# Attention softmax denominators: two-level summation of probability tiles on GpSimd and VectorE, with the row-sum matmuls regrouped per four rounds

A Trainium2 kernel in raw Bass, reviewed for correctness before it was run.

## The reference

~~~python
import numpy as np
import jax
import jax.numpy as jnp
def _softmax(x, axis=-1):
    return jax.nn.softmax(x, axis=axis)
def _gelu(x):
    return jax.nn.gelu(x, approximate=True)
def _silu(x):
    return jax.nn.silu(x)
def _sigmoid(x):
    return jax.nn.sigmoid(x)
def _layernorm(x, axis=-1, eps=1e-05):
    m = jnp.mean(x, axis=axis, keepdims=True)
    v = jnp.var(x, axis=axis, keepdims=True)
    return (x - m) / jnp.sqrt(v + eps)
def _scatter_add(tgt, idx, src, axis=0):
    return tgt.at[idx].add(src)
def _segment_sum(src, seg, n):
    return jax.ops.segment_sum(src, seg, n)
kernel_name = 'mk_prb_d1_jaxref_r4_09bffb'
def setup_inputs(seed: int=0):
    np.random.seed(seed)
    _w = jnp.asarray
    def _L0_attn_setup():
        import jax, jax.numpy as jnp
        import numpy as np
        import math
        N_EMBD = 512
        N_HEADS = 16
        HEAD_DIM = N_EMBD // N_HEADS
        CTX = 512
        def alibi_bias(seq_len: int, n_heads: int) -> jnp.ndarray:
            i = jnp.arange(seq_len)[:, None]
            j = jnp.arange(seq_len)[None, :]
            pos = jnp.where(j <= i, (j - i).astype(jnp.float32), 0.0)
            slopes = 2.0 ** (-8.0 / jnp.arange(1, n_heads + 1, dtype=jnp.float32))
            return slopes[:, None, None] * pos[None, :, :]
        def causal_mask(seq_len: int) -> jnp.ndarray:
            i = jnp.arange(seq_len)[:, None]
            j = jnp.arange(seq_len)[None, :]
            return jnp.where(j > i, -jnp.inf, 0.0).astype(jnp.float32)
        key = jax.random.key(seed)
        k_x, k_qkv, k_o = jax.random.split(key, 3)
        scale = 1.0 / math.sqrt(N_EMBD)
        x = jax.random.normal(k_x, (2, CTX, N_EMBD), dtype=jnp.float32)
        W_qkv = jax.random.normal(k_qkv, (N_EMBD, 3 * N_EMBD), dtype=jnp.float32) * scale
        W_o = jax.random.normal(k_o, (N_EMBD, N_EMBD), dtype=jnp.float32) * scale
        return {'x': x, 'W_qkv': W_qkv, 'W_o': W_o}
    _L0_attn_in = _L0_attn_setup()
    def _L0_ffn_setup():
        import jax, jax.numpy as jnp
        import numpy as np
        B, S, H, E = (4, 512, 512, 8)
        key = jax.random.key(seed)
        k_x, k_wg, k_w, k_b = jax.random.split(key, 4)
        x = jax.random.normal(k_x, (B, S, H), dtype=jnp.float32)
        wg = jax.random.normal(k_wg, (H, E), dtype=jnp.float32) * (1.0 / np.sqrt(H))
        W = jax.random.normal(k_w, (E, H, H), dtype=jnp.float32) * (1.0 / np.sqrt(H))
        b = jax.random.normal(k_b, (E, H), dtype=jnp.float32) * 0.01
        return {'x': x, 'wg': wg, 'W': W, 'b': b}
    _L0_ffn_in = _L0_ffn_setup()
    _d = {'L0_attn_x': _L0_attn_in['x'], 'L0_attn_W_qkv': _L0_attn_in['W_qkv'], 'L0_attn_W_o': _L0_attn_in['W_o'], 'L0_ffn_wg': _L0_ffn_in['wg'], 'L0_ffn_W': _L0_ffn_in['W'], 'L0_ffn_b': _L0_ffn_in['b']}
    _x0 = _d['L0_attn_x']
    _d['L0_attn_x'] = jax.random.normal(jax.random.fold_in(jax.random.key(seed), 1), (2, 2048, 512), dtype=_x0.dtype)
    del _x0
    return _d
def reference(L0_attn_x, L0_attn_W_qkv, L0_attn_W_o, L0_ffn_wg, L0_ffn_W, L0_ffn_b):
    def _L0_attn_ref(x, W_qkv, W_o):
        import jax, jax.numpy as jnp
        import numpy as np
        import math
        N_EMBD = 512
        N_HEADS = 16
        HEAD_DIM = N_EMBD // N_HEADS
        CTX = 512
        def alibi_bias(seq_len: int, n_heads: int) -> jnp.ndarray:
            i = jnp.arange(seq_len)[:, None]
            j = jnp.arange(seq_len)[None, :]
            pos = jnp.where(j <= i, (j - i).astype(jnp.float32), 0.0)
            slopes = 2.0 ** (-8.0 / jnp.arange(1, n_heads + 1, dtype=jnp.float32))
            return slopes[:, None, None] * pos[None, :, :]
        def causal_mask(seq_len: int) -> jnp.ndarray:
            i = jnp.arange(seq_len)[:, None]
            j = jnp.arange(seq_len)[None, :]
            return jnp.where(j > i, -jnp.inf, 0.0).astype(jnp.float32)
        bsz, seq_len, n_embd = x.shape
        qkv = jnp.einsum('bsd,de->bse', x, W_qkv)
        q, k, v = jnp.split(qkv, 3, axis=-1)
        def to_heads(t):
            return t.reshape(bsz, seq_len, N_HEADS, HEAD_DIM).transpose(0, 2, 1, 3)
        q, k, v = (to_heads(q), to_heads(k), to_heads(v))
        attn = jnp.einsum('bhqd,bhkd->bhqk', q, k) / math.sqrt(HEAD_DIM)
        attn = attn + alibi_bias(seq_len, N_HEADS)[None] + causal_mask(seq_len)[None, None]
        attn = jax.nn.softmax(attn, axis=-1)
        y = jnp.einsum('bhqk,bhkd->bhqd', attn, v)
        y = y.transpose(0, 2, 1, 3).reshape(bsz, seq_len, n_embd)
        return jnp.einsum('bsd,de->bse', y, W_o)
    def _L0_ffn_ref(x, wg, W, b):
        import jax, jax.numpy as jnp
        import numpy as np
        B, S, H, E = (4, 512, 512, 8)
        Bv, Sv, Hv = x.shape
        Ev = W.shape[0]
        xt = x.reshape(-1, Hv)
        logits = xt @ wg
        probs = jax.nn.softmax(logits, axis=-1)
        idx = jnp.argmax(probs, axis=-1)
        gate = jnp.take_along_axis(probs, idx[:, None], axis=1)
        onehot = jax.nn.one_hot(idx, Ev, dtype=x.dtype)
        expert_out = jnp.einsum('nh,eoh->neo', xt, W) + b[None, :, :]
        combine = onehot * gate
        out = jnp.einsum('ne,neo->no', combine, expert_out)
        return out.reshape(Bv, Sv, Hv)
    x = L0_attn_x
    xn = _layernorm(x, axis=-1)
    x = x + _L0_attn_ref(xn, L0_attn_W_qkv, L0_attn_W_o) + _L0_ffn_ref(xn, L0_ffn_wg, L0_ffn_W, L0_ffn_b)
    return x
_drawn_inputs = setup_inputs
def setup_inputs(seed=0):
    import zlib
    import numpy as np
    out = dict(_drawn_inputs(seed))
    spreads = {}
    factors = {'L0_ffn_b': 8.0}
    for name, (base, spread) in spreads.items():
        noise = np.random.default_rng([zlib.crc32(name.encode()), seed]).standard_normal(out[name].shape)
        drawn = base * np.exp(spread * noise) if base else spread * noise
        out[name] = jnp.asarray(drawn.astype(out[name].dtype))
    for name, factor in factors.items():
        out[name] = (out[name] * factor).astype(out[name].dtype)
    return out
~~~

## The kernel before

This version passed the check below.

Parts that the change does not touch are left out, as marked.

~~~python
from contextlib import ExitStack
import numpy as np
import concourse.bass as bass
from concourse import mybir
from concourse.alu_op_type import AluOpType as ALU
F32 = mybir.dt.float32
F32R = mybir.dt.float32r
BF16 = mybir.dt.bfloat16
I32 = mybir.dt.int32
ACT = mybir.ActivationFunctionType
AX = mybir.AxisListType
P = 128
B, S, D = 2, 2048, 512
H, DH = 16, 32
E = 8
N = B * S
CH = 512
NCH = N // CH
TPC = CH // P
NT = N // P
KC = D // P
HG = P // DH
G = B * H // HG
GB = H // HG
QT = S // P
QC = S // CH
SLOT_TILES = NT + E - 1
SLOTS = (SLOT_TILES + 1) * P
Y_BUFS = 2
EPS = 1e-5
NEG = -1e30
SCALE = float(np.float32(1.0) / np.sqrt(np.float32(DH)))
SLOPES = [float(np.float32(2.0) ** (np.float32(-8.0) / np.float32(i))) for i in range(1, H + 1)]
ROW_ALIBI = 3 * DH
ROW_MAX = ROW_ALIBI + 2
ROWS = ROW_MAX + 2
ROUNDS = [(c, jb) for c in range(QC) for jb in range(TPC * (c + 1))]
NR = len(ROUNDS)
MAX_UNITS = [(i, kc, hh) for i in range(QT) for kc in range(i // TPC + 1) for hh in range(HG)]
NMU = len(MAX_UNITS)
NSU = NR * HG
S_BANKS, M_BANKS, P_SLOTS = 3, 3, 4
PAIR_OF = {}
for _r, (_c, _jb) in enumerate(ROUNDS):
    if _jb < TPC * _c:
        PAIR_OF[_r] = len(PAIR_OF) // 2
NPAIR = len(PAIR_OF) // 2
PAIR_LAST = {p: r for r, p in PAIR_OF.items()}
LAST_ROUND = [max(r for r, (cc, _) in enumerate(ROUNDS) if cc == c) for c in range(QC)]
UNIT, FOLD, TURN, SPLIT = "unit", "fold", "turn", "split"
OF_CHUNK = [[u for u, (i, _, _) in enumerate(MAX_UNITS) if i // TPC == c] for c in range(QC)]
def spread(events, rounds):
    n = len(rounds)
    return {r: events[len(events) * k // n:len(events) * (k + 1) // n] for k, r in enumerate(rounds)}
def units_of(dg, *chunks):
    return [(dg, UNIT, u) for c in chunks for u in OF_CHUNK[c]]
def plan(parts, chains):
    out = [[] for _ in range(NR)]
    for part in parts:
        for r, events in part.items():
            out[r] += events
    for dg, c, r in chains:
        out[r] = [(dg, FOLD, c), *out[r], (dg, TURN, c)]
        out[r + 1] = [(dg, SPLIT, c), *out[r + 1]]
    return out
AHEAD = 9
RATE = NMU // NR
STREAM = units_of(1, *range(QC))
EARLY = STREAM[:RATE * (NR - AHEAD)]
LATE = [(0, UNIT, u) for _, _, u in STREAM[RATE * (NR - AHEAD):]]
PLAN_MID = plan([spread(LATE, range(0, AHEAD)), spread(EARLY, range(AHEAD, NR))],
                [(0, 3, AHEAD), (1, 0, AHEAD + 4), (1, 1, AHEAD + 12), (1, 2, AHEAD + 24)])
PLAN_LAST = plan([spread(LATE, range(0, AHEAD))], [(0, 3, AHEAD)])
PLAN_BEFORE = [units_of(0, 0) + [(0, FOLD, 0)] + units_of(0, 1)[:8] + [(0, TURN, 0), (0, SPLIT, 0)] + units_of(0, 1)[8:]]
PLAN_FIRST = plan([spread(units_of(0, 2), range(0, 9)), spread(units_of(0, 3), range(9, 20)),
                   spread(EARLY, range(20, NR))],
                  [(0, 1, 0), (0, 2, 9), (0, 3, 20), (1, 0, 23), (1, 1, 28), (1, 2, 36)])
def max_banks(this, before, ahead):
    mine = [e for events in this for e in events if e[1] in (UNIT, TURN)]
    theirs = [e for events in before for e in events if e[1] in (UNIT, TURN)]
    out = {}
    for k, e in enumerate(mine):
        bank = (len(mine) - 1 - k) % M_BANKS
        last = None
        if k >= M_BANKS:
            last = mine[k - M_BANKS]
# ... lines 87 to 89 left out
        out[e] = bank, last
    return out
BANKS_BEFORE = max_banks(PLAN_BEFORE, [], 0)
BANKS_FIRST = max_banks(PLAN_FIRST, PLAN_BEFORE, 0)
BANKS_MID = max_banks(PLAN_MID, PLAN_MID, 1)
BANKS_LAST = max_banks(PLAN_LAST, PLAN_MID, 1)
def plan_of(g, last):
    if last:
        return PLAN_LAST, BANKS_LAST
    if isinstance(g, int) and g == 0:
        return PLAN_FIRST, BANKS_FIRST
    return PLAN_MID, BANKS_MID
LEAVE_AT = {(LAST_ROUND[c] + 1) % NR: ((LAST_ROUND[c] + 1) // NR, c) for c in range(QC)}
QUARTERS = 4
INVERT_AT = {(LAST_ROUND[c] + 2 + k) % NR: ((LAST_ROUND[c] + 2 + k) // NR, c, k)
             for c in range(QC) for k in range(QUARTERS)}
Y_BEFORE_PAIR = {min([p for p in range(NPAIR) if PAIR_LAST[p] > (LAST_ROUND[c] + 2 + QUARTERS) % NR] or [NPAIR]):
                 ((LAST_ROUND[c] + 2 + QUARTERS) // NR, c) for c in range(QC)}
class Memory:
    pass
def wait_past(eng, sem, count):
    if not isinstance(count, int) or count > 0:
        eng.wait_ge(sem, count)
def earlier_user(u, ring, per_group):
    if u >= ring:
        return 0, u - ring
    return 1, max(v for v in range(per_group) if v % ring == u % ring)
def prenorm_alibi_attention_plus_top1_experts(nc, x, w_qkv, w_o, w_g, w_e, b_e, out):
    m = Memory()
    m.x, m.out = x.rearrange("b s d -> (b s) d"), out.rearrange("b s d -> (b s) d")
    m.w_qkv, m.w_o, m.w_g, m.w_e, m.b_e = w_qkv, w_o, w_g, w_e, b_e
    m.q_hi_d = nc.dram_tensor("q_hi_d", [G, P, S], F32).ap()
    m.q_lo_d = nc.dram_tensor("q_lo_d", [G, P, S], F32).ap()
    m.k_hi_d = nc.dram_tensor("k_hi_d", [G, P, S], F32).ap()
    m.k_lo_d = nc.dram_tensor("k_lo_d", [G, P, S], F32).ap()
    m.v_d = nc.dram_tensor("v_d", [N, D], F32).ap()
    m.xn_d = nc.dram_tensor("xn_d", [N, D], F32).ap()
    m.y_d = nc.dram_tensor("y_d", [G, P, S], F32).ap()
    m.slot_x_d = nc.dram_tensor("slot_x_d", [SLOTS, D], F32).ap()
    m.slot_y_d = nc.dram_tensor("slot_y_d", [SLOT_TILES * P, D], F32).ap()
    m.k_rows_d = nc.dram_tensor("k_rows_d", [4, H, S], F32).ap()
    m.q_rows_d = nc.dram_tensor("q_rows_d", [6, HG, S], F32).ap()
    with ExitStack() as held:
        def sb(name, shape, dt):
            return held.enter_context(nc.sbuf_tensor(name, shape, dt))
# ... lines 135 to 145 left out
        with ExitStack() as c:
            with nc.sbuf_tensor("w_nat", [P, 2, E, KC, D], F32) as m.w_nat:
                pass
            m.q_aug = c.enter_context(nc.sbuf_tensor("q_aug", [P, 2, HG, S], F32R))
            m.k_aug = c.enter_context(nc.sbuf_tensor("k_aug", [P, 2, HG, S], F32R))
            attend(nc, m)
            right = lambda n, s, d: held.enter_context(nc.sbuf_tensor(n, s, d, side="right"))
# ... lines 153 to 157 left out
def project_and_route(nc, m):
    NQK = 2 * D // P
    NG = NQK + TPC
    BANKS = 4
    AHEAD = 6
    NV = 12
    EIGHTS = P // H
    KEYS = S // EIGHTS
    ZEROED = 2
    with ExitStack() as c:
        sb = lambda n, s, d: c.enter_context(nc.sbuf_tensor(n, s, d))
        pb = lambda n, s, d: c.enter_context(nc.psum_tensor(n, s, d))
        sem = lambda n: c.enter_context(nc.semaphore(n))
# ... lines 171 to 268 left out
        with nc.Block() as block:
# ... lines 270 to 305 left out
            def _(pool):
# ... lines 307 to 327 left out
                nc.gpsimd.memset(ones_bf[:], 1.0).then_inc(made, 1)
                nc.gpsimd.iota(rank_i[:], [[-1, E]], base=E, channel_multiplier=0).then_inc(made, 1)
                nc.gpsimd.iota(full_i[:], [[P, NT]], base=0, channel_multiplier=0).then_inc(made, 1)
                nc.gpsimd.iota(tile_i[:], [[1, SLOT_TILES]], base=0, channel_multiplier=0).then_inc(made, 1)
                pool.wait_ge(made, 5)
                nc.gpsimd.affine_select(out=tri[:], in_=tri[:], compare_op=ALU.is_gt, fill=0.0, base=0,
# ... lines 334 to 340 left out
                for r in (2, 3, 4, 5):
                    pool.dma_start(q_row[r], zero_f[0:HG * EIGHTS, 0:KEYS]).then_inc(rows_stored, 16)
                nc.gpsimd.iota(key_i[:], [[1, KEYS]], base=0, channel_multiplier=KEYS).then_inc(tables, 1)
                nc.gpsimd.iota(rel_i[:], [[P, QT]], base=-P * (QT - TPC), channel_multiplier=1).then_inc(tables, 1)
                nc.gpsimd.iota(first_i[:], [[CH, QC], [0, TPC]], base=0, channel_multiplier=0).then_inc(tables, 1)
                pool.wait_ge(tables, 3)
                nc.gpsimd.tensor_copy(key_all[:], key_i[:]).then_inc(tables, 1)
# ... lines 348 to 350 left out
                pool.wait_ge(cols_loaded, 32)
                nc.gpsimd.tensor_scalar(key_f[:], key_all[:], passed_col[:, 0:1], None, ALU.subtract).then_inc(tables, 1)
                pool.wait_ge(tables, 7)
                nc.gpsimd.tensor_scalar(sk[:], key_f[:], slope_col[:, 0:1], None, ALU.mult).then_inc(tables, 1)
                pool.wait_ge(tables, 8)
                nc.gpsimd.tensor_copy(sk_hi[:], sk[:]).then_inc(tables, 1)
# ... lines 357 to 376 left out
            def _(dve):
                def norm(ch, i, half):
# ... lines 379 to 382 left out
                    dve.wait_ge(stats_done, (ch + 1) * TPC)
                    nc.vector.tensor_tensor(mean2[:], stats[:, :, 1], stats[:, :, 4], ALU.add).then_inc(var_done, 1)
                    nc.vector.tensor_tensor(diff[:], stats[:, :, 1], stats[:, :, 4], ALU.subtract).then_inc(var_done, 1)
                    nc.vector.tensor_tensor(spread[:], stats[:, :, 2], stats[:, :, 5], ALU.add).then_inc(var_done, 1)
                    dve.wait_ge(var_done, v + 3)
                    nc.vector.tensor_scalar(mean[:], mean2[:], 0.5, None, ALU.mult).then_inc(var_done, 1)
                    nc.vector.tensor_tensor(diff_sq[:], diff[:], diff[:], ALU.mult).then_inc(var_done, 1)
                    dve.wait_ge(var_done, v + 5)
                    nc.vector.tensor_scalar(between[:], diff_sq[:], 0.25, EPS, ALU.mult, ALU.add).then_inc(var_done, 1)
                    dve.wait_ge(var_done, v + 6)
                    nc.vector.scalar_tensor_tensor(var_eps[:], spread[:], 1.0 / D, between[:], ALU.mult,
                                                   ALU.add).then_inc(var_done, 1)
                    dve.wait_ge(root_done, ch + 1)
                    nc.vector.reciprocal(inv[:], root[:]).then_inc(var_done, 1)
# ... lines 397 to 400 left out
                    dve.wait_ge(var_done, v + 10)
                    nc.vector.tensor_scalar(factor[:], near_one[:], -0.5, 1.5, ALU.mult, ALU.add).then_inc(var_done, 1)
                    dve.wait_ge(var_done, v + 11)
                    nc.vector.tensor_tensor(rstd[:], inv[:], factor[:], ALU.mult).then_inc(var_done, 1)
# ... lines 405 to 432 left out
                def gates():
                    dve.wait_ge(exp_done, 1)
                    step(v.tensor_reduce(col[:], ex[:], AX.X, ALU.add))
                    step(v.reciprocal(rcp[:], col[:]))
# ... lines 437 to 513 left out
            def _(act):
# ... lines 515 to 521 left out
                def body(i, half, more):
# ... lines 523 to 528 left out
                    for e in range(NQK):
                        if e == AHEAD and more:
                            high_parts(ch + 1, 1 - half)
                        if not more and e == 3:
                            act.wait_ge(shifted, 1)
                            nc.scalar.activation(ex[:], lg[:], ACT.Exp).then_inc(exp_done, 1)
                        act.wait_ge(group_done, ch * NG + e + 1)
                        wait_past(act, hi_stored[e % BANKS], 16 * (ch * (NQK // BANKS) + e // BANKS))
                        nc.scalar.activation(st_hi[:, e % BANKS], group_ps[:, e % BANKS], ACT.Copy,
                                             scale=SCALE if e < NQK // 2 else 1.0).then_inc(copied, 1)
                    for a in range(TPC):
                        act.wait_ge(group_done, ch * NG + NQK + a + 1)
# ... lines 541 to 549 left out
            def _(pe):
# ... lines 551 to 558 left out
                def body(i, half, more):
# ... lines 560 to 567 left out
                    for n in range(NG):
# ... lines 569 to 575 left out
                        if n == NQK and not more:
                            pe.wait_ge(hot_ready, 1)
                            nc.tensor.matmul(rank_ps, tri[:], hot_bf[:], start=True, stop=True)
                            nc.tensor.matmul(total_ps, ones_bf[:], hot_bf[:], start=True, stop=True).then_inc(counted, 1)
                        if n == 0:
                            wait_past(pe, copied, ch * NG)
# ... lines 582 to 598 left out
def attend(nc, m):
    with ExitStack() as c:
        sb = lambda n, s, d: c.enter_context(nc.sbuf_tensor(n, s, d))
        pb = lambda n, s, d: c.enter_context(nc.psum_tensor(n, s, d))
        sem = lambda n: c.enter_context(nc.semaphore(n))
        q_aug, k_aug = m.q_aug, m.k_aug
        v_sb = sb("v_sb", [P, 2, QT, P], F32)
        probs = sb("probs_sb", [P, P_SLOTS, HG, CH], F32)
        pair_sum = sb("pair_sum", [P, 2, HG, CH], F32)
        bias = sb("bias", [P, 2, HG * QT], F32)
        part_max = sb("part_max", [P, QT * HG, QC], F32)
# ... lines 610 to 612 left out
        max_lo = sb("max_lo", [HG * TPC, 2, P], F32R)
        den_sb = sb("den_sb", [P, 2, CH], F32)
        y_sb = sb("y_sb", [P, 2, CH], F32)
        score_ps = pb("score_ps", [P, S_BANKS, CH], F32)
        max_ps = pb("max_ps", [P, M_BANKS, CH], F32)
        y_ps = pb("y_ps", [P, CH], F32)
        den_ps = pb("den_ps", [P, CH], F32)
        aug_loaded = [sem("aug_loaded0"), sem("aug_loaded1")]
        first_loaded = sem("first_loaded")
        v_loaded = [sem("v_loaded0"), sem("v_loaded1")]
        max_rows_loaded = [sem("max_rows_loaded0"), sem("max_rows_loaded1")]
        y_stored = [sem("y_stored0"), sem("y_stored1")]
        max_scored, max_taken = sem("max_scored"), sem("max_taken")
        max_blank, folded, neg_done, max_turned, max_hi_done, max_lo_done = (
            sem("max_blank"), sem("folded"), sem("neg_done"), sem("max_turned"), sem("max_hi_done"), sem("max_lo_done"))
        bias_ready, scored, exp_done, pv_done, pair_added, pair_used = (
            sem("bias_ready"), sem("scored"), sem("probs_ready"), sem("pv_done"), sem("pair_added"), sem("pair_used"))
        experts_loaded = sem("experts_loaded")
        accs_left, inverted, y_done = sem("accs_left"), sem("inverted"), sem("y_done")
        xn_loaded, slots_stored = [sem("xn_loaded0"), sem("xn_loaded1")], sem("slots_stored")
        AUG = 16 * 8
        MAX_ROWS = 16 * (1 + 2 * HG)
        def groups(eng, step):
            step(0, 0, True, False)
            step(1, 1, False, False)
            with eng.Fori(1, G // 2 - 1) as i:
                step(2 * i, 0, False, False)
                step(2 * i + 1, 1, False, False)
            step(G - 2, 0, False, False)
            step(G - 1, 1, False, True)
        def base(eng, g, per_group):
            if isinstance(g, int):
                return g * per_group
            r = eng.alloc_register(f"base{nc.next_id()}")
            eng.reg_mov(r, g * per_group)
            return eng.snap(r, min_val=2 * per_group, max_val=G * per_group)
        with nc.Block() as block:
            @block.sync
            def _(sp):
                def load_qk(g, half, here, loaded):
                    gb = g % GB
                    for part, (kk, qq) in enumerate(((m.k_hi_d, m.q_hi_d), (m.k_lo_d, m.q_hi_d), (m.k_hi_d, m.q_lo_d))):
                        rows = slice(part * DH, (part + 1) * DH)
                        for aug, d in ((k_aug, kk), (q_aug, qq)):
                            sp.dma_start(aug[rows, half, :, here].bitcast(F32),
                                         d[g].rearrange("(h d) n -> d h n", d=DH)[:, :, here]).then_inc(loaded, 16)
                    sp.dma_start(k_aug[ROW_ALIBI:ROWS, half, :, here].bitcast(F32),
                                 m.k_rows_d.rearrange("r (g h) n -> g r h n", h=HG)[gb][:, :, here]).then_inc(loaded, 16)
                    sp.dma_start(q_aug[ROW_ALIBI:ROWS, half, :, here].bitcast(F32), m.q_rows_d[0:4, :, here]).then_inc(loaded, 16)
                def load(g, half):
                    wait_past(sp, pv_done, (g - 1) * NR)
                    if isinstance(g, int) and g == 1:
                        sp.wait_ge(slots_stored, 16 * NT)
# ... lines 666 to 682 left out
                def y_out(g, cc):
                    sp.wait_ge(y_done, g * QC + cc + 1)
                    sp.dma_start(m.y_d[g, :, cc * CH:(cc + 1) * CH], y_sb[:, cc % 2]).then_inc(y_stored[cc % 2], 16)
                def step(g, half, first, last):
                    if first:
                        max_rows(0, 1, 0)
# ... lines 689 to 691 left out
                    else:
                        sp.wait_ge(pv_done, g * NR)
                        for e in range(E):
                            sp.dma_start(m.w_nat[:, 1 - e // (E // 2), e % (E // 2)], m.w_e[e].rearrange("(k p) n -> p k n", p=P)).then_inc(
# ... lines 696 to 726 left out
            def _(pool):
                def bias_of(g, half):
                    wait_past(pool, exp_done, (g - 1) * NSU)
                    nc.gpsimd.tensor_copy(bias[:, half], m.alibi_bias[:, bass.ts(g % GB, HG * QT)]).then_inc(bias_ready, 1)
                bias_of(0, 0)
                xn_t = m.xn_d.rearrange("(n p) d -> p n d", p=P)
                pool.wait_ge(aug_loaded[0], AUG)
                for k, buffer in enumerate((q_aug, k_aug)):
                    rows_sb = buffer[:, 1].bitcast(F32).rearrange("p h (n d) -> p (h n) d", d=D)
                    pool.dma_start(rows_sb, xn_t[:, k * NT // 2:(k + 1) * NT // 2]).then_inc(xn_loaded[k], 16)
                for k, buffer in enumerate((q_aug, k_aug)):
                    rows_sb = buffer[:, 1].bitcast(F32).rearrange("p h (n d) -> p (h n) d", d=D)
                    pool.wait_ge(xn_loaded[k], 16)
                    for n in range(NT // 2):
                        t = k * NT // 2 + n
                        pool.indirect_dma_start(
                            m.slot_x_d, bass.IndirectOffsetOnAxis(ap=m.slot[:, t:t + 1], axis=0),
                            rows_sb[:, n], None).then_inc(slots_stored, 16)
                def normalise(g, cc):
                    n = g * QC + cc
                    pool.wait_ge(inverted, (n + 1) * QUARTERS)
                    nc.gpsimd.tensor_tensor(y_sb[:, cc % 2], y_sb[:, cc % 2], den_sb[:, cc % 2], ALU.mult).then_inc(y_done, 1)
                def step(g, half, first, last):
                    if not last:
                        bias_of(g + 1, 1 - half)
                    exps, used = base(pool, g, NSU), base(pool, g, NPAIR)
                    for p in range(NPAIR + 1):
                        if p in Y_BEFORE_PAIR:
                            back, cc = Y_BEFORE_PAIR[p]
                            if not (first and back):
                                normalise(g - back, cc)
                        if p == NPAIR:
                            break
                        r1 = PAIR_LAST[p]
                        s0, s1 = (r1 - 1) % P_SLOTS, r1 % P_SLOTS
                        if not (first and p < 2):
                            pool.wait_ge(pair_used, used + (p - 1))
                        for hh in range(HG):
                            pool.wait_ge(exp_done, exps + (r1 * HG + hh + 1))
                            nc.gpsimd.tensor_tensor(pair_sum[:, p % 2, hh], probs[:, s0, hh], probs[:, s1, hh],
                                                    ALU.add).then_inc(pair_added, 1)
                groups(pool, step)
                normalise(G - 1, QC - 1)
            @block.vector
            def _(dve):
                nc.vector.memset(neg_max[:], 0.0).then_inc(max_blank, 1)
                dve.wait_ge(max_blank, 1)
                part = part_max[:].rearrange("p (h i) k -> p h i k", h=HG)
                def take_max(u, bank, units):
                    i, kc, hh = MAX_UNITS[u]
                    w = min(CH, (i + 1) * P - kc * CH)
                    dve.wait_ge(max_scored, units + (u + 1))
                    nc.vector.tensor_reduce(part_max[:, hh * QT + i, kc:kc + 1], max_ps[:, bank, 0:w], AX.X,
                                            ALU.max).then_inc(max_taken, 1)
                def fold(g, cc, units):
                    n = g * QC + cc
                    dve.wait_ge(max_taken, units + (OF_CHUNK[cc][-1] + 1))
                    nc.vector.tensor_reduce(row_max[:].rearrange("p (h i) -> p h i", h=HG),
                                            part[:, :, cc * TPC:(cc + 1) * TPC, 0:cc + 1], AX.X, ALU.max).then_inc(folded, 1)
                    wait_past(dve, max_turned, n)
                    dve.wait_ge(folded, n + 1)
                    nc.vector.tensor_tensor(neg_max[:, 0:HG * TPC], m.max_shift[:, bass.ts(n % (GB * QC), HG * TPC)], row_max[:],
                                            ALU.subtract).then_inc(neg_done, 1)
                def low_rows(g, cc, bank):
                    dve.wait_ge(max_hi_done, g * QC + cc + 1)
                    nc.vector.tensor_tensor(max_lo[:, cc % 2], max_ps[0:HG * TPC, bank, 0:P], max_hi[:, cc % 2].bitcast(F32),
                                            ALU.subtract).then_inc(max_lo_done, 1)
                def maxima(events, banks, g, units):
                    for dg, kind, n in events:
                        if kind == UNIT:
                            take_max(n, banks[dg, kind, n][0], units[dg])
                        elif kind == FOLD:
                            fold(g + dg, n, units[dg])
                        elif kind == SPLIT:
                            low_rows(g + dg, n, banks[dg, TURN, n][0])
                def invert(g, cc, k):
                    dve.wait_ge(accs_left, 2 * (g * QC + cc + 1))
                    quarter = den_sb[:, cc % 2, bass.ts(k, CH // QUARTERS)]
                    nc.vector.reciprocal(quarter, quarter).then_inc(inverted, 1)
                def step(g, half, first, last):
                    events, banks = plan_of(g, last)
                    units = base(dve, g, NMU), None if last else base(dve, g + 1, NMU)
                    for r in range(NR):
                        maxima(events[r], banks, g, units)
                        if r in INVERT_AT:
                            back, cc, k = INVERT_AT[r]
                            if not (first and back):
                                invert(g - back, cc, k)
                maxima(PLAN_BEFORE[0], BANKS_BEFORE, 0, (0, None))
                groups(dve, step)
                for k in range(QUARTERS):
                    invert(G - 1, QC - 1, k)
            @block.scalar
            def _(act):
                def maxima(events, banks, g):
                    for dg, kind, n in events:
                        if kind == SPLIT:
                            act.wait_ge(max_turned, (g + dg) * QC + n + 1)
                            wait_past(act, max_rows_loaded[n % 2], MAX_ROWS * ((g + dg) * (QC // 2) + n // 2))
                            nc.scalar.activation(max_hi[:, n % 2], max_ps[0:HG * TPC, banks[dg, TURN, n][0], 0:P],
                                                 ACT.Copy).then_inc(max_hi_done, 1)
                def leave(g, cc):
                    act.wait_ge(pv_done, g * NR + LAST_ROUND[cc] + 1)
                    wait_past(act, y_stored[cc % 2], 16 * (g * (QC // 2) + cc // 2))
                    nc.scalar.activation(y_sb[:, cc % 2], y_ps[:], ACT.Copy).then_inc(accs_left, 1)
                    nc.scalar.activation(den_sb[:, cc % 2], den_ps[:], ACT.Copy).then_inc(accs_left, 1)
                def step(g, half, first, last):
                    events, banks = plan_of(g, last)
                    act.wait_ge(bias_ready, g + 1)
                    units, rounds, adds = base(act, g, NSU), base(act, g, NR), base(act, g, NPAIR * HG)
                    for r, (cc, jb) in enumerate(ROUNDS):
# ... lines 838 to 840 left out
                        if not (first and back):
                            act.wait_ge(pv_done, rounds + (e + 1 - back * NR))
                            if e in PAIR_OF:
                                act.wait_ge(pair_added, adds + ((PAIR_OF[e] + 1 - back * NPAIR) * HG))
                        dist = jb - TPC * cc + QT - TPC
                        for hh in range(HG):
                            act.wait_ge(scored, units + (r * HG + hh + 1))
                            nc.scalar.activation(probs[:, r % P_SLOTS, hh, off:CH],
                                                 score_ps[:, (r * HG + hh) % S_BANKS, off:CH], ACT.Exp,
                                                 bias=bias[:, half, hh * QT + dist:hh * QT + dist + 1]).then_inc(exp_done, 1)
                        if r in LEAVE_AT:
                            back, done = LEAVE_AT[r]
# ... lines 853 to 858 left out
            def _(pe):
# ... lines 860 to 866 left out
                def max_unit(half, u, bank):
# ... lines 868 to 874 left out
                    last.then_inc(max_scored, 1)
                def maxima(events, banks, g, half, taken):
                    for dg, kind, n in events:
                        if (dg, kind, n) == (1, UNIT, 0):
                            pe.wait_ge(aug_loaded[1 - half], AUG * ((g + 1) // 2 + 1))
                        bank, earlier = banks[dg, kind, n]
                        bank_free(earlier, g, taken)
                        if kind == UNIT:
                            max_unit((half + dg) % 2, n, bank)
                        else:
                            pe.wait_ge(neg_done, (g + dg) * QC + n + 1)
                            nc.tensor.transpose(max_ps[:, bank, 0:P], neg_max[:], m.ident[:]).then_inc(max_turned, 1)
                def score_unit(half, r, hh, first, exps):
                    cc, jb = ROUNDS[r]
                    off = max(0, jb - TPC * cc) * P
                    diag = jb >= TPC * cc
                    u = r * HG + hh
                    back, e = earlier_user(u, S_BANKS, NSU)
                    if not (first and back):
                        pe.wait_ge(exp_done, exps + (e + 1 - back * NSU))
                    last = nc.tensor.matmul(score_ps[:, u % S_BANKS, off:CH], k_aug[0:ROWS, half, hh, jb * P:(jb + 1) * P],
                                            q_aug[0:ROWS, half, hh, cc * CH + off:(cc + 1) * CH], start=True, stop=not diag)
                    if diag:
                        last = nc.tensor.matmul(score_ps[:, u % S_BANKS, off:off + P], m.ident_bf[:], m.mask_kq[:],
                                                start=False, stop=True)
                    last.then_inc(scored, 1)
                def pair_product(p, start, adds):
                    for hh in range(HG):
                        pe.wait_ge(pair_added, adds + (p * HG + hh + 1))
                        last = nc.tensor.matmul(den_ps[hh * DH:(hh + 1) * DH, :], m.ones[:], pair_sum[:, p % 2, hh],
                                                start=start, stop=False)
                    last.then_inc(pair_used, 1)
                def value_products(g, half, r, exps, adds):
                    cc, jb = ROUNDS[r]
                    off = max(0, jb - TPC * cc) * P
                    final = r == LAST_ROUND[cc]
                    if jb == 0:
                        wait_past(pe, accs_left, 2 * (g * QC + cc))
                    pe.wait_ge(exp_done, exps + (r + 1) * HG)
                    if r - 2 in PAIR_LAST.values():
                        p = PAIR_OF[r - 2]
                        pair_product(p, ROUNDS[r - 2] == (cc, 1), adds)
                    if r not in PAIR_OF:
                        for hh in range(HG):
                            nc.tensor.matmul(den_ps[hh * DH:(hh + 1) * DH, off:CH], m.ones[:],
                                             probs[:, r % P_SLOTS, hh, off:CH], start=jb == 0, stop=final)
                    for hh in range(HG):
                        last = nc.tensor.matmul(y_ps[hh * DH:(hh + 1) * DH, off:CH],
                                                v_sb[:, half, jb, hh * DH:(hh + 1) * DH],
                                                probs[:, r % P_SLOTS, hh, off:CH], start=jb == 0, stop=final)
                    last.then_inc(pv_done, 1)
                def step(g, half, first, last):
                    if first:
                        pe.wait_ge(aug_loaded[0], AUG)
                    pe.wait_ge(v_loaded[half], 16 * (g // 2 + 1))
                    exps, adds = base(pe, g, NSU), base(pe, g, NPAIR * HG)
                    taken = base(pe, g, NMU), None if last else base(pe, g + 1, NMU)
                    plan, banks = plan_of(g, last)
                    for r in range(NR + 1):
                        events = [e for e in plan[r] if e[1] in (UNIT, TURN)] if r < NR else []
                        if r < NR and ROUNDS[r][1] == 0:
                            cc = ROUNDS[r][0]
                            pe.wait_ge(max_rows_loaded[cc % 2], MAX_ROWS * (g * (QC // 2) + cc // 2 + 1))
                        for hh in range(HG):
                            if r < NR:
                                score_unit(half, r, hh, first, exps)
                            maxima(events[len(events) * hh // HG:len(events) * (hh + 1) // HG], banks, g, half, taken)
                        if r:
                            value_products(g, half, r - 1, exps, adds)
                pe.wait_ge(first_loaded, AUG)
                maxima([e for e in PLAN_BEFORE[0] if e[1] in (UNIT, TURN)], BANKS_BEFORE, 0, 0, (0, None))
                groups(pe, step)
def run_experts(nc, m):
    with ExitStack() as c:
        sb = lambda n, s, d: c.enter_context(nc.sbuf_tensor(n, s, d))
        pb = lambda n, s, d: c.enter_context(nc.psum_tensor(n, s, d))
        sem = lambda n: c.enter_context(nc.semaphore(n))
        wT_hi, wT_lo = (t[:].rearrange("p a h n -> p (a h n)").rearrange("p (e k d) -> p e k d", e=E, k=KC)
                        for t in (m.q_aug, m.k_aug))
        w_nat = [m.w_nat[:, 1, e] for e in range(E // 2)] + [m.w_nat[:, 0, e] for e in range(E // 2)]
        w_order = [*range(E // 2, E), *range(E // 2)]
        bias_all = sb("bias_all", [P, E, D], F32)
        rows = sb("rows", [P, 2, D], F32)
        rT_hi = sb("rT_hi", [P, 2, KC, P], F32R)
        rT_lo = sb("rT_lo", [P, 2, KC, P], F32R)
        y_rows = sb("y_rows", [P, 2, D], F32)
# ... lines 961 to 970 left out
        NW = E * KC
        WO_AT = 1
# ... lines 973 to 981 left out
        with nc.Block() as block:
# ... lines 983 to 1028 left out
            def _(dve):
# ... lines 1030 to 1040 left out
                def body(j, i, half, more):
# ... lines 1042 to 1045 left out
                    wait_past(dve, y_stored[half], 16 * i)
                    nc.vector.tensor_tensor(y_rows[:, half], prod_ps[:, half], bias_all[:, e], ALU.add).then_inc(y_done, 1)
                    if is_tile(j, WO_AT):
                        dve.wait_ge(wo_hi_done, 1)
# ... lines 1050 to 1087 left out
def combine(nc, m):
    BUFS = 4
    with ExitStack() as c:
        sb = lambda n, s, d: c.enter_context(nc.sbuf_tensor(n, s, d))
        pb = lambda n, s, d: c.enter_context(nc.psum_tensor(n, s, d))
        sem = lambda n: c.enter_context(nc.semaphore(n))
# ... lines 1094 to 1106 left out
        with nc.Block() as block:
# ... lines 1108 to 1146 left out
            def _(dve):
# ... lines 1148 to 1153 left out
                for ch in range(NCH):
                    dve.wait_ge(x_loaded[ch % BUFS], 16 * (ch // BUFS + 1))
                    for a in range(TPC):
# ... lines 1157 to 1160 left out
                        dve.wait_ge(attn_done, n + 1)
                        nc.vector.tensor_tensor(r_sb[:, a], attn_ps[:, n % (2 * TPC)], x_sb[:, ch % BUFS, a], ALU.add).then_inc(added, 1)
                        dve.wait_ge(added, n + 1)
                        nc.vector.scalar_tensor_tensor(o_sb[:, ch % 2, a], e_sb[:, ch % BUFS, a],
                                                       m.gate[:, bass.ds(n, 1)], r_sb[:, a],
                                                       ALU.mult, ALU.add).then_inc(out_done, 1)
                    if ch + 2 < NCH:
                        low_part(ch + 2)
# ... lines 1169 to 1180 left out
def kernel(**inputs):
# ... lines 1182 to 1186 left out
    for name in names:
        a = np.ascontiguousarray(inputs[name])
        arrays[f"in_{name}"] = a
        args.append(nc.dram_tensor(f"in_{name}", a.shape, mybir.dt.from_np(a.dtype), kind="ExternalInput").ap())
    args.append(nc.dram_tensor("out_rows", (B, S, D), F32, kind="ExternalOutput").ap())
# ... lines 1192 to 1195 left out
~~~

## The change

The kernel forms softmax denominators with a ones-matmul over sums of probability tiles from off-diagonal rounds. This version adds two pair sums into a quad sum first, so the TensorEngine runs half as many denominator matmuls over such sums. The second-level addition is split by head: GpSimd takes heads 0 and 1, and VectorE takes heads 2 and 3. The row-sum matmuls also move into the middle of the next round's score units, and the GpSimd normalisation is scheduled by round instead of by pair.

~~~diff
--- before.py
+++ after.py
@@ -45,8 +45,12 @@
     if _jb < TPC * _c:
         PAIR_OF[_r] = len(PAIR_OF) // 2
 NPAIR = len(PAIR_OF) // 2
 PAIR_LAST = {p: r for r, p in PAIR_OF.items()}
+NQUAD = NPAIR // 2
+QUAD_LAST = {PAIR_LAST[2 * k + 1]: k for k in range(NQUAD)}
+POOL_HEADS = 2
+QUAD_AT = 3
 LAST_ROUND = [max(r for r, (cc, _) in enumerate(ROUNDS) if cc == c) for c in range(QC)]
 UNIT, FOLD, TURN, SPLIT = "unit", "fold", "turn", "split"
 OF_CHUNK = [[u for u, (i, _, _) in enumerate(MAX_UNITS) if i // TPC == c] for c in range(QC)]
 def spread(events, rounds):
@@ -102,10 +106,9 @@
 LEAVE_AT = {(LAST_ROUND[c] + 1) % NR: ((LAST_ROUND[c] + 1) // NR, c) for c in range(QC)}
 QUARTERS = 4
 INVERT_AT = {(LAST_ROUND[c] + 2 + k) % NR: ((LAST_ROUND[c] + 2 + k) // NR, c, k)
              for c in range(QC) for k in range(QUARTERS)}
-Y_BEFORE_PAIR = {min([p for p in range(NPAIR) if PAIR_LAST[p] > (LAST_ROUND[c] + 2 + QUARTERS) % NR] or [NPAIR]):
-                 ((LAST_ROUND[c] + 2 + QUARTERS) // NR, c) for c in range(QC)}
+NORMALISE_AT = {(LAST_ROUND[c] + 2 + QUARTERS) % NR: ((LAST_ROUND[c] + 2 + QUARTERS) // NR, c) for c in range(QC)}
 class Memory:
     pass
 def wait_past(eng, sem, count):
     if not isinstance(count, int) or count > 0:
@@ -624,10 +627,11 @@
         y_stored = [sem("y_stored0"), sem("y_stored1")]
         max_scored, max_taken = sem("max_scored"), sem("max_taken")
         max_blank, folded, neg_done, max_turned, max_hi_done, max_lo_done = (
             sem("max_blank"), sem("folded"), sem("neg_done"), sem("max_turned"), sem("max_hi_done"), sem("max_lo_done"))
-        bias_ready, scored, exp_done, pv_done, pair_added, pair_used = (
-            sem("bias_ready"), sem("scored"), sem("probs_ready"), sem("pv_done"), sem("pair_added"), sem("pair_used"))
+        bias_ready, scored, exp_done, pv_done, pair_added, pool_added, dve_added, quad_used = (
+            sem("bias_ready"), sem("scored"), sem("probs_ready"), sem("pv_done"), sem("pair_added"), sem("pool_added"), sem("dve_added"),
+            sem("quad_used"))
         experts_loaded = sem("experts_loaded")
         accs_left, inverted, y_done = sem("accs_left"), sem("inverted"), sem("y_done")
         xn_loaded, slots_stored = [sem("xn_loaded0"), sem("xn_loaded1")], sem("slots_stored")
         AUG = 16 * 8
@@ -748,24 +752,33 @@
                     nc.gpsimd.tensor_tensor(y_sb[:, cc % 2], y_sb[:, cc % 2], den_sb[:, cc % 2], ALU.mult).then_inc(y_done, 1)
                 def step(g, half, first, last):
                     if not last:
                         bias_of(g + 1, 1 - half)
-                    exps, used = base(pool, g, NSU), base(pool, g, NPAIR)
-                    for p in range(NPAIR + 1):
-                        if p in Y_BEFORE_PAIR:
-                            back, cc = Y_BEFORE_PAIR[p]
+                    exps, quads = base(pool, g, NSU), base(pool, g, NQUAD)
+                    adds, by_dve = base(pool, g, NPAIR * HG), base(pool, g, NQUAD * (HG - POOL_HEADS))
+                    for r in range(NR):
+                        if r in NORMALISE_AT:
+                            back, done = NORMALISE_AT[r]
                             if not (first and back):
-                                normalise(g - back, cc)
-                        if p == NPAIR:
-                            break
-                        r1 = PAIR_LAST[p]
-                        s0, s1 = (r1 - 1) % P_SLOTS, r1 % P_SLOTS
-                        if not (first and p < 2):
-                            pool.wait_ge(pair_used, used + (p - 1))
+                                normalise(g - back, done)
+                        if r not in PAIR_LAST.values():
+                            continue
+                        p = PAIR_OF[r]
+                        k, second = p // 2, p % 2
+                        s0, s1 = (r - 1) % P_SLOTS, r % P_SLOTS
+                        if second and not (first and k == 0):
+                            pool.wait_ge(quad_used, quads + k)
+                        if not second and not (first and k == 0):
+                            pool.wait_ge(dve_added, by_dve + k * (HG - POOL_HEADS))
                         for hh in range(HG):
-                            pool.wait_ge(exp_done, exps + (r1 * HG + hh + 1))
-                            nc.gpsimd.tensor_tensor(pair_sum[:, p % 2, hh], probs[:, s0, hh], probs[:, s1, hh],
+                            pool.wait_ge(exp_done, exps + (r * HG + hh + 1))
+                            nc.gpsimd.tensor_tensor(pair_sum[:, (k + second) % 2, hh], probs[:, s0, hh], probs[:, s1, hh],
                                                     ALU.add).then_inc(pair_added, 1)
+                        if second:
+                            for hh in range(POOL_HEADS):
+                                pool.wait_ge(pair_added, adds + (p * HG + hh + 1))
+                                nc.gpsimd.tensor_tensor(pair_sum[:, k % 2, hh], pair_sum[:, k % 2, hh],
+                                                        pair_sum[:, 1 - k % 2, hh], ALU.add).then_inc(pool_added, 1)
                 groups(pool, step)
                 normalise(G - 1, QC - 1)
             @block.vector
             def _(dve):
@@ -802,13 +815,21 @@
                 def invert(g, cc, k):
                     dve.wait_ge(accs_left, 2 * (g * QC + cc + 1))
                     quarter = den_sb[:, cc % 2, bass.ts(k, CH // QUARTERS)]
                     nc.vector.reciprocal(quarter, quarter).then_inc(inverted, 1)
+                def add_pairs(k, hh, adds):
+                    dve.wait_ge(pair_added, adds + ((2 * k + 1) * HG + hh + 1))
+                    nc.vector.tensor_tensor(pair_sum[:, k % 2, hh], pair_sum[:, k % 2, hh], pair_sum[:, 1 - k % 2, hh],
+                                            ALU.add).then_inc(dve_added, 1)
                 def step(g, half, first, last):
                     events, banks = plan_of(g, last)
+                    adds = base(dve, g, NPAIR * HG)
                     units = base(dve, g, NMU), None if last else base(dve, g + 1, NMU)
                     for r in range(NR):
                         maxima(events[r], banks, g, units)
+                        if r - QUAD_AT in QUAD_LAST:
+                            for hh in range(POOL_HEADS, HG):
+                                add_pairs(QUAD_LAST[r - QUAD_AT], hh, adds)
                         if r in INVERT_AT:
                             back, cc, k = INVERT_AT[r]
                             if not (first and back):
                                 invert(g - back, cc, k)
@@ -897,38 +918,53 @@
                     if diag:
                         last = nc.tensor.matmul(score_ps[:, u % S_BANKS, off:off + P], m.ident_bf[:], m.mask_kq[:],
                                                 start=False, stop=True)
                     last.then_inc(scored, 1)
-                def pair_product(p, start, adds):
+                def quad_product(k, start, sums):
                     for hh in range(HG):
-                        pe.wait_ge(pair_added, adds + (p * HG + hh + 1))
-                        last = nc.tensor.matmul(den_ps[hh * DH:(hh + 1) * DH, :], m.ones[:], pair_sum[:, p % 2, hh],
+                        if hh < POOL_HEADS:
+                            pe.wait_ge(pool_added, sums[0] + (k * POOL_HEADS + hh + 1))
+                        else:
+                            pe.wait_ge(dve_added, sums[1] + (k * (HG - POOL_HEADS) + hh - POOL_HEADS + 1))
+                        last = nc.tensor.matmul(den_ps[hh * DH:(hh + 1) * DH, :], m.ones[:], pair_sum[:, k % 2, hh],
                                                 start=start, stop=False)
-                    last.then_inc(pair_used, 1)
-                def value_products(g, half, r, exps, adds):
+                    last.then_inc(quad_used, 1)
+                def exps_of(g, r, exps):
                     cc, jb = ROUNDS[r]
-                    off = max(0, jb - TPC * cc) * P
-                    final = r == LAST_ROUND[cc]
                     if jb == 0:
                         wait_past(pe, accs_left, 2 * (g * QC + cc))
                     pe.wait_ge(exp_done, exps + (r + 1) * HG)
-                    if r - 2 in PAIR_LAST.values():
-                        p = PAIR_OF[r - 2]
-                        pair_product(p, ROUNDS[r - 2] == (cc, 1), adds)
+                def has_row_sums(r):
+                    return r not in PAIR_OF or r - QUAD_AT in QUAD_LAST
+                def start_of_sums(cc):
+                    return min(r for r, (c, _) in enumerate(ROUNDS) if c == cc and has_row_sums(r))
+                def row_sums(g, r, exps, sums):
+                    cc, jb = ROUNDS[r]
+                    off = max(0, jb - TPC * cc) * P
+                    exps_of(g, r, exps)
+                    if r - QUAD_AT in QUAD_LAST:
+                        quad_product(QUAD_LAST[r - QUAD_AT], start_of_sums(cc) == r, sums)
                     if r not in PAIR_OF:
                         for hh in range(HG):
                             nc.tensor.matmul(den_ps[hh * DH:(hh + 1) * DH, off:CH], m.ones[:],
-                                             probs[:, r % P_SLOTS, hh, off:CH], start=jb == 0, stop=final)
+                                             probs[:, r % P_SLOTS, hh, off:CH],
+                                             start=start_of_sums(cc) == r and r - QUAD_AT not in QUAD_LAST, stop=r == LAST_ROUND[cc])
+                def value_products(g, half, r, exps):
+                    cc, jb = ROUNDS[r]
+                    off = max(0, jb - TPC * cc) * P
+                    if not has_row_sums(r):
+                        exps_of(g, r, exps)
                     for hh in range(HG):
                         last = nc.tensor.matmul(y_ps[hh * DH:(hh + 1) * DH, off:CH],
                                                 v_sb[:, half, jb, hh * DH:(hh + 1) * DH],
-                                                probs[:, r % P_SLOTS, hh, off:CH], start=jb == 0, stop=final)
+                                                probs[:, r % P_SLOTS, hh, off:CH], start=jb == 0, stop=r == LAST_ROUND[cc])
                     last.then_inc(pv_done, 1)
                 def step(g, half, first, last):
                     if first:
                         pe.wait_ge(aug_loaded[0], AUG)
                     pe.wait_ge(v_loaded[half], 16 * (g // 2 + 1))
-                    exps, adds = base(pe, g, NSU), base(pe, g, NPAIR * HG)
+                    exps = base(pe, g, NSU)
+                    sums = base(pe, g, NQUAD * POOL_HEADS), base(pe, g, NQUAD * (HG - POOL_HEADS))
                     taken = base(pe, g, NMU), None if last else base(pe, g + 1, NMU)
                     plan, banks = plan_of(g, last)
                     for r in range(NR + 1):
                         events = [e for e in plan[r] if e[1] in (UNIT, TURN)] if r < NR else []
@@ -938,12 +974,15 @@
                         for hh in range(HG):
                             if r < NR:
                                 score_unit(half, r, hh, first, exps)
                             maxima(events[len(events) * hh // HG:len(events) * (hh + 1) // HG], banks, g, half, taken)
+                            if r and hh == HG // 2 - 1 and has_row_sums(r - 1):
+                                row_sums(g, r - 1, exps, sums)
                         if r:
-                            value_products(g, half, r - 1, exps, adds)
+                            value_products(g, half, r - 1, exps)
                 pe.wait_ge(first_loaded, AUG)
-                maxima([e for e in PLAN_BEFORE[0] if e[1] in (UNIT, TURN)], BANKS_BEFORE, 0, 0, (0, None))
+                events = [e for e in PLAN_BEFORE[0] if e[1] in (UNIT, TURN)]
+                maxima(events, BANKS_BEFORE, 0, 0, (0, None))
                 groups(pe, step)
 def run_experts(nc, m):
     with ExitStack() as c:
         sb = lambda n, s, d: c.enter_context(nc.sbuf_tensor(n, s, d))
~~~

## The check

The check is the build for the chip, then a run in the instruction-level simulator with its race detector on. The run must end, and the outputs must be finite and agree with the reference within bounds. The ways it can end:

A. it passes
B. a data race: two accesses to the same memory (SBUF, PSUM or DRAM) that nothing orders, a PSUM bank conflict among them
C. a semaphore race: a wait that different increments can meet, or an increment or clear that is not ordered with a wait and can change what the wait sees
D. deadlock or hang: instructions wait on each other for ever, whether the build finds the cycle, the simulator stops, or the run times out
E. NaN or inf turns up in an output or on the way
F. wrong values: finite, but they differ from the reference by more than the check allows
G. a read of memory that was never written or still holds another tile's data, or an access out of bounds
H. the build refuses the kernel: no space, an operand or instruction that the hardware rules do not allow, or a check of the builder such as low-precision accumulation
I. the chip stops the program with an error

## The review, before the run

**Tables.** `NR` is 40 and `NPAIR` is 12. `PAIR_LAST` is 5, 7, 13, 15, 17, 19, 25, 27, 29, 31, 33, 35. `QUAD_LAST` is {7:0, 15:1, 19:2, 27:3, 31:4, 35:5}, so the quad products fall at rounds 10, 18, 22, 30, 34 and 38. Each lies in the chunk that owns its pairs.

**den_ps flags.** `start_of_sums` gives 0, 8, 18 and 30.
- Rounds 0 and 8 start with a diagonal product at `off` 0, which covers all 512 columns.
- Rounds 18 and 30 start with a full-width quad product and have no diagonal product.
- Each head has its own 32-partition quadrant, so one head's start cannot clear another's bits (the Trainium skill, PSUM page).
- Every round is counted once. Chunk 1 gets quad 0 and rounds 8–11, chunk 2 gets quads 1–2 and 20–23, and chunk 3 gets quads 3–5 and 36–39.

**den_ps reuse.** `exps_of` waits on `accs_left` at `jb == 0`. It runs in `row_sums` for round 0 and in `value_products` for rounds 4, 12 and 24. Both come before the chunk's first write to either accumulator. `pv_done` still follows the last denominator matmul in program order.

**Counts per group.** `pair_added` rises by 48; the second-level adds do not touch it, so ACT's slot-release waits stay exact. `pool_added` and `dve_added` rise by 12 each, and `quad_used` by 6. The bases `NQUAD * POOL_HEADS`, `NQUAD * (HG - POOL_HEADS)` and `NQUAD` match. Each semaphore has one incrementing engine.

**pair_sum reuse.** Quad k's first pair and result use buffer k%2; its second pair uses the other. Six quads per group keep the parity across groups.
- The second pair overwrites quad k−1's result, ordered by `pool.wait_ge(quad_used, quads + k)`.
- The first pair overwrites quad k−1's scratch. For heads 2 and 3 this is ordered by `pool.wait_ge(dve_added, by_dve + k * (HG - POOL_HEADS))`.
- GpSimd's and VectorE's second-level reads are both behind `pair_added` waits that cover both pairs.

**Least trusted place.** For heads 0 and 1, the scratch is read by GpSimd's own add and then overwritten by GpSimd, with no wait on `pool_added`.
- From quad 0 to 1, the product at round 10 precedes the scores of round 13, so the order is also carried through PE and ACT. Quad 2 to 3 and the group boundary work the same way.
- From quad 1 to 2, the overwrite comes at round 17 but PE waits for `pool_added` only at step 19. Quads 3 to 4 and 4 to 5 are alike.
- There only the instruction order of one engine separates an earlier read from a later write. Both touch the same partitions, so each Q7 core does its own read before its own write (the Trainium skill, GPSIMD Engine Reference).
- The hazard is a write after a read, not a stale read. A detector that demands a semaphore even here would report it.

**Deadlock.** The tightest chains close forwards.
- Pair 4 (round 17) waits for VectorE's add at its round 18. That needs max units from PE step 18 and pair 3, which was added after round 15. ACT first needs pair 4 at round 20.
- Pair 5 needs product 1, at PE step 19. That needs the round-18 VectorE add and GpSimd's quad 1 add, both earlier.
- Pair 8 waits for VectorE round 30 and ACT needs it at 32. Pair 10 waits for VectorE round 34 and ACT needs it at 36.
- `row_sums` now blocks PE between heads 1 and 2 of the next round. What it waits for (exps of round r−1, GpSimd's quad adds, adds at VectorE round r−1, `leave` at ACT round 0) needs no score or max unit behind it.
- `NORMALISE_AT` is rounds 9, 17, 29 and 5 of the next group. Each follows its four inversions (VectorE rounds 8, 16, 28 and 4), and `y_done` keeps chunk order.

**Other checks.** There is no new SBUF or PSUM space, and two extra semaphores. The extra base registers are few. All additions are fp32 and start at partition 0. `pair_sum` is fully written before it is read. Reassociating four positive terms is harmless.

Chances: A 71%, B 16%, C 2%, D 5%, E 1%, F 2%, G 1%, H 2%, I 0%.

Forecast: A.

## The result

The version failed with a data race.

~~~text
RaceCondition: Single-core race (core 0)
WRITE(pair_sum) without proper synchronization with prior op READ(pair_sum) which is Pool instruction #184, but this WRITE is only synchronized with Pool instructions through #183.
Prior Instruction I-3606 :  PL TensorTensor wait:S[pair_added]>=13 out=[dt.float32@pair_sum_set+2048:[[4096, 128], [1, 512]]] in=[dt.float32@pair_sum_set+2048:[[4096, 128], [1, 512]], dt.float32@pair_sum_set:[[4096, 128], [1, 512]]] op=AluOpType.add  update:S[pool_added]++1
Current Instruction I-3613 :  PL TensorTensor wait:S[probs_ready]>=69 out=[dt.float32@pair_sum_set:[[4096, 128], [1, 512]]] in=[dt.float32@probs_sb_set:[[8192, 128], [1, 512]], dt.float32@probs_sb_set+2048:[[8192, 128], [1, 512]]] op=AluOpType.add  update:S[pair_added]++1
~~~

## The repair

A later version passed the same check. Against the failing version:

~~~diff
--- before.py
+++ after.py
@@ -749,32 +749,34 @@
                 def normalise(g, cc):
                     n = g * QC + cc
                     pool.wait_ge(inverted, (n + 1) * QUARTERS)
                     nc.gpsimd.tensor_tensor(y_sb[:, cc % 2], y_sb[:, cc % 2], den_sb[:, cc % 2], ALU.mult).then_inc(y_done, 1)
                 def step(g, half, first, last):
                     if not last:
                         bias_of(g + 1, 1 - half)
                     exps, quads = base(pool, g, NSU), base(pool, g, NQUAD)
                     adds, by_dve = base(pool, g, NPAIR * HG), base(pool, g, NQUAD * (HG - POOL_HEADS))
+                    by_pool = base(pool, g, NQUAD * POOL_HEADS)
                     for r in range(NR):
                         if r in NORMALISE_AT:
                             back, done = NORMALISE_AT[r]
                             if not (first and back):
                                 normalise(g - back, done)
                         if r not in PAIR_LAST.values():
                             continue
                         p = PAIR_OF[r]
                         k, second = p // 2, p % 2
                         s0, s1 = (r - 1) % P_SLOTS, r % P_SLOTS
                         if second and not (first and k == 0):
                             pool.wait_ge(quad_used, quads + k)
                         if not second and not (first and k == 0):
                             pool.wait_ge(dve_added, by_dve + k * (HG - POOL_HEADS))
+                            pool.wait_ge(pool_added, by_pool + k * POOL_HEADS)
                         for hh in range(HG):
                             pool.wait_ge(exp_done, exps + (r * HG + hh + 1))
                             nc.gpsimd.tensor_tensor(pair_sum[:, (k + second) % 2, hh], probs[:, s0, hh], probs[:, s1, hh],
                                                     ALU.add).then_inc(pair_added, 1)
                         if second:
                             for hh in range(POOL_HEADS):
                                 pool.wait_ge(pair_added, adds + (p * HG + hh + 1))
                                 nc.gpsimd.tensor_tensor(pair_sum[:, k % 2, hh], pair_sum[:, k % 2, hh],
                                                         pair_sum[:, 1 - k % 2, hh], ALU.add).then_inc(pool_added, 1)
~~~

## Which parts matter

Each of these was run through the same check:

- only the part of the repair at lines 758 to 758 (from `for r in range(NR):`) of the failing version: failed with a data race, as before

## Why

**Decoding the message.** `pair_sum` is `[P, 2, HG, CH]`, so one buffer holds 4 × 512 = 2048 elements and one row 4096. Offset 0 is buffer 0, head 0; offset 2048 is buffer 1, head 0.

- The prior instruction waits for `pair_added` >= 13. In group 0 that is `adds + (p * HG + hh + 1)` with p = 3 and hh = 0. It is quad 1's second-level add for head 0, with its result in buffer 1 and its scratch read from buffer 0.
- The current instruction waits for `probs_ready` >= 69, which is `r * HG + hh + 1` with r = 17 and hh = 0. Its inputs are probability slots 0 and 1, as 16 % 4 and 17 % 4 give. Round 17 closes pair 4, so k = 2, `second` is 0, and `pair_sum[:, (k + second) % 2, hh]` is buffer 0.

GpSimd therefore overwrites the scratch that its own earlier add reads. This is a write after a read on one engine.

**Why nothing orders the two.** Before pair 4 the code waits `pool.wait_ge(dve_added, by_dve + k * (HG - POOL_HEADS))`, which is `dve_added` >= 4. VectorE's adds for quad 1 waited for `pair_added` up to 3 × 4 + 3 + 1 = 16, which is GpSimd's first-level add for pair 3, head 3. That add directly precedes the second-level add of head 0 in GpSimd's order. This fits "through #183" against a reader that is #184.

The second-level add raises `pool_added`, and only PE waits on that semaphore. For quad 1, PE does so in `row_sums` for round 18, which runs in step 19. The scores behind round 17's exponentials were issued in step 17. ACT's reuse of round 17's slot waits for the products of round 13 and for pair 2's additions. Neither path carries the read back to GpSimd in time.

At the step from quad 0 to quad 1 the order does come round. PE waits for `pool_added` in step 11, before it issues the scores of round 13, so no report arises there.

**The repair.** `pool.wait_ge(pool_added, by_pool + k * POOL_HEADS)` asks for 4 at k = 2. That counts both GpSimd second-level adds of quads 0 and 1. The prior read has finished when the count is reached, so the overwrite is ordered directly.

GpSimd raises the semaphore in instructions that stand earlier in its own order. Each of them waits for first-level adds that stand earlier still, so the wait adds no cycle.

The line `by_pool = base(pool, g, NQUAD * POOL_HEADS)` only supplies the group's starting count. Run alone it failed as before. The wait is the line that removes the fault. The wait without the base line is not run, and it would name an undefined variable. The repair has no other lines.

The wait is a real completion order, not a change that hides the access from the detector. Whether the machine needed it is a separate matter, taken up under the chip.

**Not settled.** The run stopped at its first report. By the same rounds, head 1 and the steps from quad 3 to 4 and from 4 to 5 lack the order too. Those were not reported separately. The added wait covers them.

## On a chip

Harm on a chip looks unlikely and was not run. The Trainium skill's GPSIMD Engine Reference says that each Q7 core serves the same 16 partitions of every instruction and starts the next once it has finished its share. The stale read measured there needs a different core's partitions, while here each core would overwrite only scratch that it has itself already read. The page gives no explicit guarantee for this case.

## The review in hindsight

The review found the fault. Its least trusted place names the buffer, the heads, round 17 against PE step 19, and the missing wait on `pool_added`. It even wrote "A detector that demands a semaphore even here would report it." It then chose A at 71% and gave B 16%.

The step that went wrong is to rest the forecast on "each Q7 core does its own read before its own write". That argues about the chip, while the check is a race detector. To choose A was to assume, without support, that the detector credits one engine's instruction order for an overwrite.

The code pointed the other way. Same-engine waits stand throughout, such as `pool.wait_ge(pair_added, adds + (p * HG + hh + 1))` and `dve.wait_ge(folded, n + 1)`, so issue order alone was not being relied on there. Those guard reads after writes and so do not prove the rule for overwrites. Still, the review cited no passing line that leaves an overwrite to engine order.

The same overwrite also had its wait for heads 2 and 3 in `dve_added` and none for heads 0 and 1. That asymmetry was visible under `if not second and not (first and k == 0):`, whose one wait is on `dve_added`. Its counts, denominator flags and deadlock chains found no false fault.

## What to carry to other kernels

When work on a buffer is split between two engines, list for each later overwrite every reader on both sides, the overwriting engine included. Find the wait that covers each reader's completion. In this run the detector did not take GpSimd's instruction order as ordering for a write after a read. An indirect path through other engines can cover one trip of a schedule and miss the next, so work out each trip with real round numbers. An argument that the chip would behave well does not close a race-check suspicion.
